# A change to a kernel

A Trainium2 kernel in Tile for eight cores. Each change is traced through the code before it is run; then its result is given, and at the end why.

## The inputs

From the reference program:

~~~python
kernel_name = 'mk_xattn_ffn_d1_seqx_r4_061976'
~~~

The reference program's inputs, by name, type and shape, before any split over the cores:

~~~text
x: bfloat16 [8, 256, 512]
ctx_2048: bfloat16 [8, 256, 512]
L0_xattn_Wq: bfloat16 [512, 512]
L0_xattn_Wk: bfloat16 [128, 512]
L0_xattn_Wv: bfloat16 [128, 512]
L0_xattn_Wfc: bfloat16 [512, 512]
L0_xattn_bfc: bfloat16 [512]
L0_ffn_gate_weight: bfloat16 [8, 512]
L0_ffn_gate_w: bfloat16 [8, 352, 512]
L0_ffn_up_w: bfloat16 [8, 352, 512]
L0_ffn_down_w: bfloat16 [8, 512, 352]
L0_ffn_sh_gate_w: bfloat16 [704, 512]
L0_ffn_sh_up_w: bfloat16 [704, 512]
L0_ffn_sh_down_w: bfloat16 [512, 704]
~~~

## The kernel

This version passes the check below.

~~~python
from contextlib import ExitStack
import concourse.bass as bass
import concourse.tile as tile
from concourse import mybir
from concourse.libnrt import PhysicalAddress, get_dma_mask_from_physical, logical_to_physical_core_id
from concourse.masks import make_identity
from concourse.kernels.custom_comms.operand import DstId, remote_transfer
BF = mybir.dt.bfloat16
F32 = mybir.dt.float32
ALU = mybir.AluOpType
ACT = mybir.ActivationFunctionType
AX = mybir.AxisListType
ENG = mybir.EngineType
GROUPS = [list(range(8))]
ALL = ("core_a", "core_b", "hbm")
P = 128
FC = [(0, 128), (128, 128), (256, 96)]
OVER = 1e34
VMAX = 1e3
SHIFT = 180.0
NK = 32
LIMIT = 64
PIECES = [(0, 1, 4, 0, 2), (1, 4, 8, 0, 1), (2, 4, 8, 1, 2)]
def input_shard_spec():
    return {
        "x": (ALL, None, None),
        "ctx_2048": (ALL, None, None),
        "L0_ffn_gate_w": (ALL, None, None),
        "L0_ffn_up_w": (ALL, None, None),
        "L0_ffn_down_w": (ALL, None, None),
        "L0_ffn_sh_gate_w": ("hbm", ("core_a", "core_b")),
        "L0_ffn_sh_up_w": ("hbm", ("core_a", "core_b")),
        "L0_ffn_sh_down_w": (("core_a", "core_b"), "hbm"),
    }
def _mask(arm, r):
    first = arm.logical - arm.logical % 8
    src, dst = (logical_to_physical_core_id(first + i, arm.node_id_4, trn_type="TRN2") for i in (r, 0))
    return src, dst, get_dma_mask_from_physical(src, dst)
def kernel(tc: tile.TileContext, ins: dict, outs: list) -> None:
    nc = tc.nc
    out = outs[0]
    x, ctx = ins["x"], ins["ctx_2048"]
    V, S, G, T = nc.vector, nc.scalar, nc.gpsimd, nc.tensor
    ORDERED = {ENG.PE, ENG.DVE, ENG.Activation}
    with ExitStack() as es:
        big = es.enter_context(tc.sbuf_pool(name="big", bufs=1))
        work = es.enter_context(tc.sbuf_pool(name="work", bufs=2))
        sEp = es.enter_context(tc.sbuf_pool(name="sE", bufs=8))
        stage = es.enter_context(tc.sbuf_pool(name="stage", bufs=1))
        st0_cm = tc.sbuf_pool(name="st0", bufs=1)
        st0 = st0_cm.__enter__()
        xs = big.tile([P, 2, 512], BF, name="xs")
        cs = st0.tile([P, 2, 512], BF, name="cs")
        wk = st0.tile([P, 512], BF, name="wk")
        wq = st0.tile([P, 4, 512], BF, name="wq")
        rx = big.tile([P, 8192], BF, name="rx")
        every = rx[:].rearrange("p (r t d) -> p r t d", r=8, t=2)
        wfc = rx[:, 0:2048].rearrange("p (a d) -> p a d", a=4)
        gw = rx[:, 2048:3584].rearrange("p (a d) -> p a d", a=3)
        uw = rx[:, 3584:5120].rearrange("p (a d) -> p a d", a=3)
        dw = rx[:, 5120:6528].rearrange("p (a d) -> p a d", a=4)
        sgu = stage.tile([P, 2, 3, 128], BF, name="sgu")
        sd = rx[:, 6528:6880]
        wv = rx[:, 6880:7392]
        bfcB = rx[:, 7392:7904]
        bfc = stage.tile([1, 512], BF, name="bfc")
        rw = stage.tile([8, 512], BF, name="rw")
        wqr = ins["L0_xattn_Wq"].rearrange("(a p) d -> p a d", p=P)
        nc.sync.dma_start(out=xs[:], in_=x[0].rearrange("(t p) d -> p t d", p=P))
        nc.scalar.dma_start(out=wk[:], in_=ins["L0_xattn_Wk"][:, :])
        nc.scalar.dma_start(out=cs[:], in_=ctx[0].rearrange("(t p) d -> p t d", p=P))
        nc.sync.dma_start(out=wq[:, 0:2], in_=wqr[:, 0:2])
        nc.sync.dma_start(out=wq[:, 2:4], in_=wqr[:, 2:4])
        nc.sync.dma_start(out=wv, in_=ins["L0_xattn_Wv"][:, :])
        for w, nm in enumerate(("L0_ffn_sh_gate_w", "L0_ffn_sh_up_w")):
            nc.sync.dma_start(out=sgu[:, w, 0:2, :], in_=ins[nm][0:256, :].rearrange("(a p) d -> p a d", p=P))
            nc.sync.dma_start(out=sgu[:96, w, 2, :], in_=ins[nm][256:352, :])
        nc.sync.dma_start(out=sd, in_=ins["L0_ffn_sh_down_w"][:, :])
        for wt_, nm in ((gw, "L0_ffn_gate_w"), (uw, "L0_ffn_up_w")):
            nc.sync.dma_start(out=wt_[:, 0:2, :], in_=ins[nm][0, 0:256].rearrange("(a p) d -> p a d", p=P))
        nc.sync.dma_start(out=dw, in_=ins["L0_ffn_down_w"][0].rearrange("(a p) f -> p a f", p=P))
        for wt_, nm in ((gw, "L0_ffn_gate_w"), (uw, "L0_ffn_up_w")):
            nc.sync.dma_start(out=wt_[:96, 2, :], in_=ins[nm][0, 256:352])
        nc.sync.dma_start(out=wfc, in_=ins["L0_xattn_Wfc"].rearrange("(a p) d -> p a d", p=P))
        nc.sync.dma_start(out=rw[:], in_=ins["L0_ffn_gate_weight"][:, :])
        nc.sync.dma_start(out=bfc[:], in_=ins["L0_xattn_bfc"][:].unsqueeze(0))
        nc.sync.dma_start(out=bfcB, in_=ins["L0_xattn_bfc"][:].partition_broadcast(P))
        dummy = st0.tile([P, 512], BF, name="dummy")
        identt = big.tile([P, P], BF, name="ident")
        ident = identt[:]
        Kp = big.tile([P, 8, 256], BF, name="Kp")
        KB = big.tile([P, 8, 4, NK], BF, name="KB")
        Qaug = big.tile([P, 2, 32, 32], BF, name="Qaug")
        selK = st0.tile([P, 8, 4, 32], BF, name="selK")
        shA = stage.tile([P, 1088], BF, name="shA")
        exA = [stage.tile([P, 8 * fn + 512], BF, name=f"exA{j}") for j, (f0, fn) in enumerate(FC)]
        V1 = big.tile([P, 2, 8, 17], BF, name="V1")
        nhalf = big.tile([P, 1], F32, name="nhalf")
        biasK = big.tile([P, 1], F32, name="biasK")
        V.memset(dummy[:], 0.0)
        G.memset(shA[:, 960:1088].bitcast(F32), 0.0)
        make_identity(nc, ident)
        G.memset(nhalf[:], -0.5)
        G.memset(selK[:].rearrange("p a b c -> p (a b c)").bitcast(F32), 0.0)
        G.memset(Qaug[:].rearrange("p a b c -> p (a b c)").bitcast(F32), 0.0)
        G.memset(Qaug[:, :, :, 17], SHIFT)
        ln, stats_done = {}, [False, False]
        def ln_stats(src, t, name):
            st = work.tile([P, 6], F32, name=name + "st")
            mv = work.tile([P, 2], F32, name=name + "mv")
            ve = work.tile([P, 1], F32, name=name + "ve")
            rs = work.tile([P, 1], F32, name=name + "rs")
            ln[name, t] = (mv, rs)
            V.bn_stats(out=st[:], in_=src)
            yield
            V.bn_aggr(out=mv[:], in_=st[:])
            yield
            V.tensor_scalar_add(ve[:], mv[:, 1:2], 1e-5)
            G.tensor_tensor(out=rs[:], in0=ve[:], in1=nhalf[:], op=ALU.pow)
        def evac(o, i, eng, scale=None):
            if eng == "v":
                if scale is None:
                    V.tensor_copy(o, i)
                else:
                    V.tensor_scalar_mul(o, i, scale)
            elif eng == "g":
                G.tensor_copy(o, i)
            elif scale is None:
                S.copy(o, i)
            else:
                S.mul(o, i, scale)
        xn = st0.tile([P, 2, 512], BF, name="xn")
        xnT = st0.tile([P, 4, 256], BF, name="xnT")
        cT = stage.tile([P, 4, 256], BF, name="cT")
        wkT = st0.tile([P, 4, P], BF, name="wkT")
        wvT = stage.tile([P, 4, P], BF, name="wvT")
        wqT = st0.tile([P, 4, 512], BF, name="wqT")
        kT = st0.tile([P, 256], BF, name="kT")
        wfcT = big.tile([P, 4, 512], BF, name="wfcT")
        rwT = big.tile([P, 4, 8], BF, name="rwT")
        a_sh = big.tile([P, 8, 1088], BF, name="a_sh")
        a_ex = [big.tile([P, 8, 8 * fn + 512], BF, name=f"a_ex{j}") for j, (f0, fn) in enumerate(FC)]
        QM0 = big.tile([P, 2, 8, 128], BF, name="QM0")
        cc_cm = tc.collective(replica_groups=GROUPS, sems=4,
                              shared_outs=[a_sh[:], a_ex[0][:], a_ex[1][:], a_ex[2][:]])
        cc = cc_cm.__enter__()
        sems = cc.sems
        arrivals = []
        def arrive():
            sem, inc, dst = arrivals.pop(0)
            cc.wait_inc(sem, inc, acquire=[dst])
        def bcast(i, dst, src):
            inc = cc.remote_dma_broadcast_einops(dst, src, remote_sem=sems[i], repeat="R p f -> S p R f")
            arrivals.append((sems[i], inc, dst))
        def tr4(pool, src, dst, n_in=P, n_out=P, eng="v", scale=None, name="ptr"):
            pt = pool.tile([P, 4, 128], BF, name=name)
            for k in range(4):
                T.transpose(pt[:n_out, k, 0:n_in], src(k), identt[:n_in, 0:n_in])
            yield
            evac(dst, pt[:n_out, :, 0:n_in], eng, scale)
        def run(g):
            for _ in g:
                pass
        def rows(w, *idx):
            return lambda k: w[idx + (slice(k * 128, (k + 1) * 128),)]
        def qtr(pool, t, c0, n, dst, name="pf", eng="v"):
            pt = pool.tile([P, 4, 128], BF, name=name)
            for c in range(n):
                T.transpose(pt[:, c, :], Qaug[:, t, 4 * (c0 + c):4 * (c0 + c) + 4, :].rearrange("p h s -> p (h s)"), ident)
            yield
            evac(dst, pt[:, 0:n, :], eng)
        SC = {"v": "v", "a": "a", "g": "v"}
        def f_sgu(pool, g):
            pt = pool.tile([P, 2, 352], BF, name="ptr")
            for w in range(2):
                for j, (f0, fn) in enumerate(FC):
                    T.transpose(pt[:, w, f0:f0 + fn], sgu[:fn, w, j, :], identt[:fn, 0:fn])
            yield
            evac(shA[:, 0:704].rearrange("p (w f) -> p w f", w=2), pt[:], g)
        def f_sd(pool, g):
            pt = pool.tile([P, 3, 128], BF, name="ptr")
            for j, (f0, fn) in enumerate(FC):
                T.transpose(pt[:fn, j, :], sd[:, f0:f0 + fn], ident)
            yield
            evac(shA[:, 704:960].rearrange("p (a d) -> p a d", a=2), pt[:, 0:2, :], "a", 0.5)
            evac(shA[:96, 960:1088], pt[:96, 2, :], "a", 0.5)
            bcast(0, a_sh[:], shA[:])
        with tc.psum_pool(name="ps0", bufs=3) as ps0, tc.psum_pool(name="psj", bufs=4) as psj, \
                tc.psum_pool(name="psd", bufs=1) as psd, tc.manual_schedule(engines=ORDERED):
            pd = psd.tile([P, 512], F32, name="pd")
            for _ in range(7):
                T.matmul(pd[:], dummy[:, 0:128], dummy[:], start=True, stop=True)
            V.memset(KB[:], 0.0)
            g0, g1 = ln_stats(xs[:, 0, :], 0, "ln1"), ln_stats(xs[:, 1, :], 1, "ln1")
            next(g0), next(g1)
            tk = tr4(ps0, rows(wk, slice(None)), wkT[:])
            next(tk)
            next(g0), next(g1)
            run(g0)
            V.tensor_copy(selK[:, :, :, 0:16], ident.rearrange("p (c d) -> p c d", c=8).unsqueeze(2).to_broadcast([P, 8, 4, 16]))
            run(tk)
            run(g1)
            tc0 = tr4(ps0, rows(cs, slice(None), 0), cT[:, :, 0:128], eng="a")
            tc1 = tr4(ps0, rows(cs, slice(None), 1), cT[:, :, 128:256])
            next(tc0), next(tc1)
            run(tc0), run(tc1)
            V.tensor_reduce(out=biasK[:], in_=ident.rearrange("p (r s) -> p r s", s=32)[:, :, 16:18],
                            op=ALU.add, axis=AX.XY, negate=True)
            V.tensor_scalar(xn[:, 0, :], xs[:, 0, :], ln["ln1", 0][0][:, 0:1], ln["ln1", 0][1][:], ALU.subtract, ALU.mult)
            tq = [tr4(ps0, rows(wq, slice(None), a), wqT[:, :, a * 128:(a + 1) * 128], eng="aava"[a]) for a in range(4)]
            next(tq[0])
            kps = psj.tile([P, 512], F32, name="pj")
            for k in range(4):
                T.matmul(kps[:, 0:256], wkT[:, k, :], cT[:, k, :], start=(k == 0), stop=(k == 3))
            run(tq[0])
            V.tensor_copy(kT[:], kps[:, 0:256])
            next(tq[1])
            V.tensor_scalar(xn[:, 1, :], xs[:, 1, :], ln["ln1", 1][0][:, 0:1], ln["ln1", 1][1][:], ALU.subtract, ALU.mult)
            run(tq[1])
            tx = [tr4(ps0, rows(xn, slice(None), t), xnT[:, :, t * 128:(t + 1) * 128], eng="v") for t in range(2)]
            next(tx[0])
            run(tx[0])
            def kproj(i):
                kp2 = psj.tile([P, 2, 256], F32, name="pj")
                for j in range(2):
                    T.matmul(kp2[:, j, :], selK[:, 2 * i + j, :, :].rearrange("p r s -> p (r s)"), kT[:], start=True, stop=True)
                if i % 2:
                    V.tensor_scalar_add(Kp[:, 2 * i:2 * i + 2, :], kp2[:], biasK[:])
                else:
                    S.activation(Kp[:, 2 * i:2 * i + 2, :], kp2[:], ACT.Identity, bias=biasK[:])
            kproj(0)
            next(tq[2])
            kproj(1)
            next(tq[3])
            run(tq[3])
            run(tq[2])
            next(tx[1])
            run(tx[1])
            sh = f_sgu(ps0, "a")
            next(sh)
            kproj(2)
            kproj(3)
            run(sh)
            for r in range(4):
                sl = slice(32 * r, 32 * r + 17)
                V.tensor_copy(KB[sl, :, r, :], Kp[sl, :, 0:NK])
            def qproj(t, eng):
                qps = psj.tile([P, 512], F32, name="pj")
                for k in range(4):
                    T.matmul(qps[:], xnT[:, k, t * 128:(t + 1) * 128], wqT[:, k, :], start=(k == 0), stop=(k == 3))
                evac(Qaug[:, t, :, 0:16], qps[:].rearrange("p (h d) -> p h d", d=16), eng)
            qproj(0, "a")
            run(f_sd(ps0, "a"))
            run(qtr(ps0, 0, 0, 4, QM0[:, 0, 0:4, :], name="ptr"))
            qproj(1, "a")
            run(qtr(ps0, 0, 4, 4, QM0[:, 0, 4:8, :], name="ptr"))
        G.memset(V1[:], 1.0)
        G.memset(exA[2][:, 768:1280].bitcast(F32), 0.0)
        st0_cm.__exit__(None, None, None)
        mid = es.enter_context(tc.sbuf_pool(name="mid", bufs=1))
        sA = es.enter_context(tc.sbuf_pool(name="sA", bufs=2))
        onesm = mid.tile([P, P], BF, name="onesm")
        ltri = mid.tile([P, P], BF, name="ltri")
        iotai = mid.tile([P, P], mybir.dt.int32, name="iotai")
        iota1 = mid.tile([P, P], BF, name="iota1")
        iota8 = mid.tile([P, 8], F32, name="iota8")
        gsb = mid.tile([P, 2, 8], F32, name="gsb")
        att = mid.tile([P, 2, 512], BF, name="att")
        attT = mid.tile([P, 4, 256], BF, name="attT")
        xsT = mid.tile([P, 4, 256], BF, name="xsT")
        xb = mid.tile([P, 2, 512], F32, name="xb")
        x1 = mid.tile([P, 2, 512], F32, name="x1")
        h = mid.tile([P, 2, 512], BF, name="h")
        hT = mid.tile([P, 4, 256], BF, name="hT")
        oh = mid.tile([P, 2, 8, 64], BF, name="oh")
        ohw = mid.tile([P, 2, 8, 64], BF, name="ohw")
        ohT = mid.tile([P, 2, 4, P], BF, name="ohT")
        hs = [mid.tile([P, 4, 512], BF, name=f"hs{t}") for t in range(2)]
        wg = mid.tile([P, 2, 4, 8], BF, name="wg")
        wg32 = mid.tile([P, 4, 8], F32, name="wg32")
        bfcT = mid.tile([P, 4], BF, name="bfcT")
        L0 = mid.tile([P, 2, 8], F32, name="L0")
        nsg = mid.tile([P, 8], F32, name="nsg")
        wt = mid.tile([P, 2, 8], BF, name="wt")
        Mb = mid.tile([P, 2, 8], BF, name="Mb")
        cnt = mid.tile([P, 2, 9], mybir.dt.int32, name="cnt")
        vmx = mid.tile([P, 1], F32, name="vmx")
        over = mid.tile([P, 2, 3], BF, name="over")
        cnt8 = mid.tile([P, 1], mybir.dt.int32, name="cnt8")
        smx = mid.tile([P, 2, 3], F32, name="smx")
        fin = mid.tile([P, 2, 512], BF, name="fin")
        def tables():
            G.memset(onesm[:], 1.0)
            G.memset(ltri[:], 1.0)
            G.affine_select(out=ltri[:], in_=ltri[:], compare_op=ALU.is_gt, fill=0.0, base=0, pattern=[[1, P]], channel_multiplier=-1)
            G.iota(iotai[:], [[1, P]], base=0, channel_multiplier=0)
            G.tensor_scalar_add(iota1[:], iotai[:], 1.0)
            G.tensor_copy(iota8[:], iotai[:, 0:8])
            G.memset(gsb[:], -3e38)
            for t in range(2):
                G.tensor_tensor(out=xb[:, t, :], in0=xs[:, t, :], in1=bfcB, op=ALU.add)
            G.memset(rx[:, 7904:8192].bitcast(F32), 0.0)
            for c0 in (3072, 4608):
                G.memset(rx[96:128, c0:c0 + 512].bitcast(F32), 0.0)
        tables()
        def f_v(pool, t):
            vps = pool.tile([P, 512], F32, name="pf")
            for k in range(4):
                T.matmul(vps[:, 0:128], cT[:, k, t * 128:(t + 1) * 128], wvT[:, k, :], start=(k == 0), stop=(k == 3))
            yield
            evac(V1[:, t, :, 0:16], vps[:, 0:128].rearrange("p (g d) -> p g d", g=8), "v")
        fills = [lambda p, g: tr4(p, rows(wv, slice(None)), wvT[:], eng=g, name="pf"),
                 lambda p, g: f_v(p, 0), lambda p, g: f_v(p, 1),
                 ]
        def f_gate(pool, j, fn, w, off, g):
            v = exA[j][:, 0:8 * fn].rearrange("p (k w f) -> p k w f", k=4, w=2)
            return tr4(pool, lambda k: w[:fn, j, k * 128:(k + 1) * 128], v[:, :, off, :], n_in=fn, eng=g, name="pf")
        def f_down(pool, j, f0, fn, g):
            yield from tr4(pool, lambda k: dw[:, k, f0:f0 + fn],
                           exA[j][:fn, 8 * fn:8 * fn + 512].rearrange("p (k f) -> p k f", k=4), n_out=fn, eng=SC[g], scale=0.5, name="pf")
            bcast(1 + j, a_ex[j][:], exA[j][:])
        for j, (f0, fn) in enumerate(FC):
            fills += [lambda p, g, j=j, fn=fn: f_gate(p, j, fn, gw, 0, g), lambda p, g, j=j, fn=fn: f_gate(p, j, fn, uw, 1, g),
                      lambda p, g, j=j, f0=f0, fn=fn: f_down(p, j, f0, fn, g)]
        def f_bfcT(pool, g):
            pt = pool.tile([P, 512], F32, name="pf")
            for k in range(4):
                T.matmul(pt[:, k:k + 1], bfc[0:1, k * 128:(k + 1) * 128], onesm[0:1, 0:1], start=True, stop=True)
            yield
            evac(bfcT[:], pt[:, 0:4], "v")
        def f_wg(pool, g):
            pt = pool.tile([P, 512], F32, name="pf")
            ptv = pt[:, 0:32].rearrange("p (i e) -> p i e", i=4)
            for i in range(4):
                for a in range(4):
                    T.matmul(ptv[:, i, :], wfc[:, a, i * 128:(i + 1) * 128], rwT[:, a, :], start=(a == 0), stop=(a == 3))
            yield
            V.tensor_copy(wg32[:], ptv)
            G.tensor_copy(wg[:, 0], wg32[:])
            G.tensor_tensor(out=wg[:, 1], in0=wg32[:], in1=wg[:, 0], op=ALU.subtract)
        def f_L0(pool, g):
            pt = pool.tile([P, 512], F32, name="pf")
            for k in range(4):
                T.matmul(pt[:, 16:24], onesm[:], rwT[:, k, :], start=(k == 0), stop=(k == 3))
            for t in range(2):
                for k in range(4):
                    T.matmul(pt[:, 8 * t:8 * t + 8], xsT[:, k, t * 128:(t + 1) * 128], rwT[:, k, :], start=(k == 0), stop=False)
                for k in range(4):
                    T.matmul(pt[:, 8 * t:8 * t + 8], bfcT[:, k:k + 1].to_broadcast([P, P]), rwT[:, k, :], start=False, stop=(k == 3))
            yield
            V.tensor_copy(L0[:], pt[:, 0:16].rearrange("p (t e) -> p t e", t=2))
            V.tensor_scalar_mul(nsg[:], pt[:, 16:24], -1.0)
        fills += [lambda p, g, a=a: tr4(p, rows(wfc, slice(None), a), wfcT[:, :, a * 128:(a + 1) * 128], eng=g, name="pf") for a in range(4)]
        fills += [lambda p, g: tr4(p, rows(rw, slice(None)), rwT[:], n_in=8, eng=g, name="pf"), f_bfcT,
                  lambda p, g: tr4(p, rows(xs, slice(None), 0), xsT[:, :, 0:128], eng=g, name="pf"),
                  lambda p, g: tr4(p, rows(xs, slice(None), 1), xsT[:, :, 128:256], eng=g, name="pf"), f_wg, f_L0]
        def chain_a(t, pool, name, eng):
            ta = tr4(pool, rows(att, slice(None), t), attT[:, :, t * 128:(t + 1) * 128], eng=eng, name=name)
            next(ta)
            yield "x"
            run(ta)
            yield "x"
            pp = pool.tile([P, 512], F32, name=name)
            for k in range(4):
                T.matmul(pp[:], attT[:, k, t * 128:(t + 1) * 128], wfcT[:, k, :], start=(k == 0), stop=(k == 3))
            lg = pool.tile([P, 512], F32, name=name)
            for k in range(4):
                for p in range(2):
                    T.matmul(lg[:, 0:8], attT[:, k, t * 128:(t + 1) * 128], wg[:, p, k, :],
                             start=(k == 0 and p == 0), stop=(k == 3 and p == 1))
            yield "x"
            V.tensor_tensor(out=x1[:, t, :], in0=pp[:], in1=xb[:, t, :], op=ALU.add)
            z1 = work.tile([P, 8], F32, name="z1")
            V.tensor_tensor(out=z1[:], in0=lg[:, 0:8], in1=L0[:, t, :], op=ALU.add)
            yield
            yield from ln_stats(x1[:, t, :], t, "ln2")
            stats_done[t] = True
            mv, rs = ln["ln2", t]
            z = work.tile([P, 8], F32, name="z")
            ln["z", t] = z
            V.scalar_tensor_tensor(out=z[:], in0=nsg[:], scalar=mv[:, 0:1], in1=z1[:], op0=ALU.mult, op1=ALU.add)
        def chain_pre(t, pool, name, e0, e1):
            yield from chain_a(t, pool, name, e0)
            yield "x"
            yield "x"
            make_h(t, V)
            cb = chain_b(t)
            next(cb)
            yield "x"
            yield "x"
            th = tr4(pool, rows(h, slice(None), t), hT[:, :, t * 128:(t + 1) * 128], eng=e1, name=name)
            next(th)
            yield "x"
            run(th)
            overflow(t)
            yield from cb
        def chain_post(t, pool, name, e1):
            r = rank(t, pool, name)
            next(r)
            yield "x"
            onehot(t, next(r))
            yield "x"
            for k in range(4):
                g = gather(t, k, pool, name, e1[k])
                next(g)
                yield "x"
                run(g)
            yield "x"
            ts = slotsT(t, pool, name, "v")
            next(ts)
            yield "x"
            run(ts)
        def make_h(t, eng):
            mv, rs = ln["ln2", t]
            eng.tensor_scalar(h[:, t, :], x1[:, t, :], mv[:, 0:1], rs[:], ALU.subtract, ALU.mult)
        def chain_b(t):
            mv, rs = ln["ln2", t]
            z = ln["z", t]
            V.tensor_reduce(out=gsb[:, t, 0:4], in_=z[:].rearrange("p (g e) -> p g e", e=2), op=ALU.max, axis=AX.X)
            yield
            g8 = work.tile([P, 8], F32, name="g8")
            V.max(out=g8[:], in_=gsb[:, t, :])
            yield
            pen = work.tile([P, 4], F32, name="pen")
            V.tensor_scalar(pen[:], gsb[:, t, 0:4], g8[:, 1:2], -1e30, ALU.is_lt, ALU.mult)
            le = work.tile([P, 8], F32, name="le")
            V.tensor_scalar(le[:], z[:], g8[:, 0:1], rs[:], ALU.subtract, ALU.mult)
            ex = work.tile([P, 8], F32, name="ex")
            sm = work.tile([P, 1], F32, name="sm")
            S.activation(ex[:], le[:], ACT.Exp, accum_out=sm[:])
            yield
            me = work.tile([P, 8], F32, name="me")
            V.tensor_tensor(out=me[:].rearrange("p (g e) -> p g e", e=2), in0=z[:].rearrange("p (g e) -> p g e", e=2),
                            in1=pen[:].unsqueeze(2).to_broadcast([P, 4, 2]), op=ALU.add)
            yield
            M = work.tile([P, 8], F32, name="Ma")
            for i in range(2):
                m8 = work.tile([P, 8], F32, name=f"m8{i}")
                V.max(out=m8[:], in_=me[:])
                yield
                ix = work.tile([P, 8], mybir.dt.uint32, name=f"ix{i}")
                V.max_index(out=ix[:], in_max=m8[:], in_values=me[:])
                yield
                ixf = work.tile([P, 1], F32, name=f"ixf{i}")
                V.tensor_copy(ixf[:], ix[:, 0:1])
                yield
                if i == 0:
                    V.tensor_scalar(M[:], iota8[:], ixf[:], None, ALU.is_equal)
                    rsm = work.tile([P, 1], F32, name="rsm")
                    V.reciprocal(rsm[:], sm[:])
                    yield
                    me2 = work.tile([P, 8], F32, name="me2")
                    V.scalar_tensor_tensor(out=me2[:], in0=M[:], scalar=-2e30, in1=me[:], op0=ALU.mult, op1=ALU.add)
                    me = me2
                    yield
                else:
                    V.scalar_tensor_tensor(out=Mb[:, t, :], in0=iota8[:], scalar=ixf[:], in1=M[:], op0=ALU.is_equal, op1=ALU.add)
                    yield
            V.scalar_tensor_tensor(out=wt[:, t, :], in0=ex[:], scalar=rsm[:], in1=Mb[:, t, :], op0=ALU.mult, op1=ALU.mult)
        def rank(t, pool, name):
            rk = pool.tile([P, 512], F32, name=name)
            T.matmul(rk[:, 0:8], ltri[:], Mb[:, t, :], start=True, stop=True)
            T.matmul(rk[:, 8:16], onesm[:], Mb[:, t, :], start=True, stop=True)
            T.matmul(rk[:, 16:19], onesm[:], over[:, t, :], start=True, stop=True)
            yield
            rp = work.tile([P, 8], BF, name="rp")
            V.scalar_tensor_tensor(out=rp[:], in0=rk[:, 0:8], scalar=1.0, in1=Mb[:, t, :], op0=ALU.add, op1=ALU.mult)
            V.tensor_scalar(cnt[:, t, 0:8], rk[:, 8:16], 1.0, 64.0, ALU.max, ALU.min)
            V.tensor_reduce(out=cnt[:, t, 8:9], in_=rk[:, 8:19], op=ALU.max, axis=AX.X)
            yield rp
        def overflow(t):
            V.tensor_copy(smx[:, t, 2:3], vmx[:])
            V.tensor_scalar(over[:, t, :], smx[:, t, :], OVER, 256.0, ALU.is_gt, ALU.mult)
        def onehot(t, rp):
            V.tensor_tensor(out=oh[:, t], in0=iota1[:, 0:64].unsqueeze(1).to_broadcast([P, 8, 64]),
                            in1=rp[:].unsqueeze(2).to_broadcast([P, 8, 64]), op=ALU.is_equal)
            G.tensor_tensor(out=ohw[:, t], in0=oh[:, t], in1=wt[:, t, :].unsqueeze(2).to_broadcast([P, 8, 64]), op=ALU.mult)
        def gather(t, k, pool, name, eng):
            pg = pool.tile([P, 512], F32, name=name)
            T.matmul(pg[:], h[:, t, k * 128:(k + 1) * 128], oh[:, t].rearrange("p e s -> p (e s)"), start=True, stop=True)
            yield
            evac(hs[t][:, k, :], pg[:], eng)
        def slotsT(t, pool, name, eng):
            ohf = ohw[:, t].rearrange("p e s -> p (e s)")
            return tr4(pool, lambda k: ohf[:, k * 128:(k + 1) * 128], ohT[:, t], eng=eng, name=name)
        with tc.psum_pool(name="psT", bufs=1) as psT,                 tc.psum_pool(name="psO", bufs=1) as psO, tc.psum_pool(name="psF", bufs=3) as psF:
            Es, ovs, QM1 = {}, {}, {}
            def stA(i):
                t, c = divmod(2 * i, 8)
                sp = psF.tile([P, 2, 4, NK], F32, name="pf")
                for j in range(2):
                    T.matmul(sp[:, j], QM0[:, t, c + j, :], KB[:, c + j], start=True, stop=True)
                V.reduce_max(out=Qaug[:, t, 4 * c:4 * c + 8, 16], in_=sp[:].rearrange("p j r k -> p (j r) k"), axis=AX.X)
            def stB(i):
                t, c = divmod(2 * i, 8)
                QM1[i] = work.tile([P, 2, 128], BF, name="QM1", bufs=3)
                return qtr(psF, t, c, 2, QM1[i][:])
            def stC(i):
                t, c = divmod(2 * i, 8)
                sts = [psT.tile([P, 2, 2, 128], F32, name=f"st{r}") for r in range(4)]
                for j in range(2):
                    for kt in range(2):
                        for r in range(4):
                            sl = slice(32 * r, 32 * r + 32)
                            T.matmul(sts[r][:, j, kt, :], Kp[sl, c + j, kt * 128:(kt + 1) * 128], QM1[i][sl, j, :],
                                     start=True, stop=True)
                for r in range(4):
                    E = sEp.tile([P, 2, 2, 128], BF, name="E")
                    S.activation(E[:], sts[r][:], ACT.Exp, scale=0.25)
                    Es[i, r] = E
            def stD(i):
                t, c = divmod(2 * i, 8)
                if c % 4 == 0:
                    ovs[i // 2] = psO.tile([P, 16, 17], F32, name="ov")
                ov = ovs[i // 2]
                for r in range(4):
                    E = Es.pop((i, r))
                    for j in range(2):
                        for kt in range(2):
                            T.matmul(ov[:, 4 * ((c + j) % 4) + r, :], E[:, j, kt, :], V1[:, kt, c + j, :],
                                     start=(kt == 0), stop=(kt == 1))
                if c % 4 == 2:
                    rc = work.tile([P, 16], F32, name="rc")
                    V.reciprocal(rc[:], ov[:, :, 16])
                    V.tensor_reduce(out=smx[:, t, c // 4:c // 4 + 1], in_=ov[:, :, 16], op=ALU.max, axis=AX.X)
                    V.tensor_tensor(out=att[:, t, (c // 4) * 256:(c // 4) * 256 + 256].rearrange("p (h d) -> p h d", d=16),
                                    in0=ov[:, :, 0:16], in1=rc[:].unsqueeze(2).to_broadcast([P, 16, 16]), op=ALU.mult)
            def f_vmx(pool, g):
                V.tensor_reduce(out=vmx[:], in_=V1[:].rearrange("p a b c -> p (a b c)"), op=ALU.max, axis=AX.X, apply_absolute_value=True)
                V.tensor_scalar_mul(vmx[:], vmx[:], OVER / VMAX)
                yield
            c0 = chain_pre(0, psF, "pf", "v", "a")
            fills.append(f_vmx)
            fills.insert(3, lambda p, g: qtr(p, 1, 0, 4, QM0[:, 1, 0:4, :], eng=g))
            fills.insert(9, lambda p, g: qtr(p, 1, 4, 4, QM0[:, 1, 4:8, :], eng=g))
            def fill(engs):
                for g in engs:
                    if fills:
                        run(fills.pop(0)(psF, g))
            def adv(nd=3):
                for _ in range(nd):
                    if next(c0, "x") == "x":
                        return
            def step(i):
                late = i >= LATE
                if i + 1 < 8:
                    stA(i + 1)
                if i < 8:
                    stC(i)
                if i >= 1:
                    stD(i - 1)
                if late:
                    adv()
                fill("va")
                if late:
                    adv()
                if i + 1 < 8:
                    b = stB(i + 1)
                    next(b)
                    run(b)
                if late:
                    adv()
                fill("vvvv")
                if late:
                    adv()
                    adv()
            LATE = 5
            with tc.manual_schedule(engines={ENG.PE, ENG.Pool}):
                stA(0)
                run(stB(0))
                for i in range(5):
                    step(i)
            with tc.manual_schedule(engines={ENG.Pool}):
                for i in range(5, 9):
                    step(i)
            assert not fills
            run(c0)
        def silu_mul(b):
            gv, uv = (x_[:, 0:384] for x_ in b)
            th = sA.tile([P, 384], F32, name="th")
            S.activation(th[:], gv, ACT.Tanh, scale=0.5)
            yield
            sl = sA.tile([P, 384], F32, name="sl")
            V.scalar_tensor_tensor(out=sl[:], in0=th[:], scalar=1.0, in1=gv, op0=ALU.add, op1=ALU.mult)
            a = sA.tile([P, 384], BF, name="a", bufs=3)
            V.tensor_tensor(out=a[:], in0=uv, in1=sl[:], op=ALU.mult)
            yield a
        def shared_gu(t, hb, b):
            for j in range(3):
                for w in range(2):
                    c0 = w * 352 + j * 128
                    for k in range(4):
                        T.matmul(b[w][:, j * 128:(j + 1) * 128], a_sh[:, 2 * k + hb, c0:c0 + 128], hT[:, k, t * 128:(t + 1) * 128],
                                 start=(k == 0), stop=(k == 3))
        def shared_down(hb, a, acc_, first):
            for j, (f0, fn) in enumerate(FC):
                T.matmul(acc_[:], a[:fn, j * 128:(j + 1) * 128], a_sh[:fn, hb::2, 704 + j * 128:832 + j * 128],
                         start=(first and j == 0), stop=False)
        def pair_gu(t, q, b, sr=None):
            for ei in range(2):
                e = 2 * q + ei
                for j, (f0, fn) in enumerate(FC):
                    for w in range(2):
                        for k in range(4):
                            c0 = k * 2 * fn + w * fn
                            o = b[w][:, (2 * j + ei) * 64:(2 * j + ei) * 64 + 64]
                            i_ = hs[t][:, k, e * 64:(e + 1) * 64]
                            if sr is not None:
                                o, i_ = o.shape_from_register(sr[e]), i_.shape_from_register(sr[e])
                            T.matmul(o, a_ex[j][:, e, c0:c0 + P], i_, start=(k == 0), stop=(k == 3))
        def pair_down(q, a, y):
            for j, (f0, fn) in enumerate(FC):
                for ei in range(2):
                    T.matmul(y[64 * ei:64 * ei + 64, :], a[:fn, (2 * j + ei) * 64:(2 * j + ei) * 64 + 64],
                             a_ex[j][:fn, 2 * q + ei, 8 * fn:8 * fn + 512], start=(j == 0), stop=(j == 2))
        def pair_scatter(t, q, y, acc_, eng, last):
            ys = sA.tile([P, 512], BF, name="ys")
            evac(ys[:], y[:], eng)
            yield
            T.matmul(acc_[:], ohT[:, t, q, :], ys[:], start=False, stop=last)
        with tc.psum_pool(name="psA", bufs=1) as psA, tc.psum_pool(name="psY", bufs=3) as psY, \
                tc.psum_pool(name="psG", bufs=1) as psG, tc.manual_schedule(engines={ENG.Pool}):
            acc = [psA.tile([P, 512], F32, name="acc")]
            gu = [[psG.tile([P, 512], F32, name=f"gu{b}{w}") for w in range(2)] for b in range(2)]
            for b in gu:
                for w in range(2):
                    T.matmul(b[w][:], Kp[:, 0, 0:128], Qaug[:, 0, 0:16, :].rearrange("p h s -> p (h s)"), start=True, stop=True)
            sr = [T.shape_register(e) for e in range(8)]
            def counts(t):
                _, regs = nc.values_load_multi_w_load_instructions(cnt[0:1, t, 0:8], engines=[ENG.PE], min_val=1, max_val=64,
                                                                   skip_runtime_bounds_check_because="clamped to 1..64 when written")
                for i in range(2):
                    T.move_shape(sr[4 * i:4 * i + 4], [[(1, v)] for v in regs[4 * i:4 * i + 4]])
            def chain1():
                yield from chain_pre(1, psY, "py", "v", "a")
                yield "x"
                yield from chain_post(1, psY, "py", "vava")
            c0, c1 = chain_post(0, psY, "py", "vava"), chain1()
            def adv(nd=3):
                for c in (c0, c1):
                    for _ in range(nd):
                        if next(c, "x") == "x":
                            break
            units = [(t, kind, q) for t in range(2) for kind, n in (("s", 2), ("p", 4)) for q in range(n)]
            N = len(units)
            flag = None
            gs, sc = {}, {}
            for n in range(N + 2):
                if n == 0:
                    arrive()
                if n == 2:
                    run(c0)
                    while not stats_done[1] and next(c1, "end") != "end":
                        pass
                    while arrivals:
                        arrive()
                    cc_cm.__exit__(None, None, None)
                    cc = es.enter_context(tc.collective(replica_groups=GROUPS, sems=3, shared_outs=[every]))
                if n < N:
                    t, kind, q = units[n]
                    if (kind, q) == ("p", 0):
                        run((c0, c1)[t])
                        if t == 1:
                            V.tensor_reduce(out=cnt8[:], in_=cnt[:, :, 8], op=ALU.max, axis=AX.X)
                            flag = nc.values_load(cnt8[0:1, :], min_val=0, max_val=1 << 20,
                                                  skip_runtime_bounds_check_because="a sum of counts")
                        counts(t)
                    b = gu[n % 2]
                    if kind == "s":
                        shared_gu(t, q, b)
                    else:
                        pair_gu(t, q, b, sr)
                    gs[n] = silu_mul(b)
                    next(gs[n])
                if 0 <= n - 1 < N:
                    a = next(gs[n - 1])
                adv()
                if n - 2 in sc:
                    for _ in sc.pop(n - 2):
                        pass
                    t2, kind2, q2 = units[n - 2]
                    if q2 == 3:
                        V.tensor_tensor(out=fin[:, t2, :], in0=acc[t2][:], in1=x1[:, t2, :], op=ALU.add)
                        acc.append(psA.tile([P, 512], F32, name="acc") if t2 == 0 else None)
                adv()
                if 0 <= n - 1 < N:
                    t1, kind1, q1 = units[n - 1]
                    if kind1 == "s":
                        shared_down(q1, a, acc[t1], q1 == 0)
                    else:
                        y = psY.tile([P, 512], F32, name="py")
                        pair_down(q1, a, y)
                        sc[n - 1] = pair_scatter(t1, q1, y, acc[t1], "a", q1 == 3)
                        next(sc[n - 1])
                adv()
        def general():
            with tc.psum_pool(name="gS", bufs=1) as gS, tc.psum_pool(name="gT", bufs=2) as gT,                     tc.psum_pool(name="gO", bufs=1) as gO, tc.psum_pool(name="gF", bufs=1) as gF:
                for i in range(16):
                    t, c = divmod(i, 8)
                    for r in range(4):
                        sl = slice(32 * r, 32 * r + 32)
                        sp = gS.tile([P, 512], F32, name=f"gs{r}")
                        T.matmul(sp[:, 0:256], QM0[sl, t, c, :], Kp[sl, c, :], start=True, stop=True)
                        V.reduce_max(out=Qaug[:, t, 4 * c + r:4 * c + r + 1, 16], in_=sp[:, 0:256], axis=AX.X)
                    qm = work.tile([P, 2, 128], BF, name="QM1", bufs=3)
                    run(qtr(gF, t, c, 1, qm[:, 0:1, :]))
                    if c % 4 == 0:
                        ov = gO.tile([P, 16, 17], F32, name="gov")
                    for r in range(4):
                        sl = slice(32 * r, 32 * r + 32)
                        st = gT.tile([P, 2, 128], F32, name="gst")
                        for kt in range(2):
                            T.matmul(st[:, kt, :], Kp[sl, c, kt * 128:(kt + 1) * 128], qm[sl, 0, :], start=True, stop=True)
                        E = sEp.tile([P, 2, 2, 128], BF, name="E")
                        S.activation(E[:, 0], st[:], ACT.Exp, scale=0.25)
                        for kt in range(2):
                            T.matmul(ov[:, 4 * (c % 4) + r, :], E[:, 0, kt, :], V1[:, kt, c, :], start=(kt == 0), stop=(kt == 1))
                    if c % 4 == 3:
                        rc = work.tile([P, 16], F32, name="rc")
                        V.reciprocal(rc[:], ov[:, :, 16])
                        V.tensor_tensor(out=att[:, t, (c // 4) * 256:(c // 4) * 256 + 256].rearrange("p (h d) -> p h d", d=16),
                                        in0=ov[:, :, 0:16], in1=rc[:].unsqueeze(2).to_broadcast([P, 16, 16]), op=ALU.mult)
            with tc.psum_pool(name="gA", bufs=1) as gA, tc.psum_pool(name="gY", bufs=3) as gY:
                acc = gA.tile([P, 512], F32, name="gacc")
                b = [gA.tile([P, 512], F32, name=f"ggu{w}") for w in range(2)]
                for t in range(2):
                    run(chain_a(t, gY, "gy", "v"))
                    make_h(t, V)
                    run(chain_b(t))
                    r = rank(t, gY, "gy")
                    next(r)
                    rpk = mid.tile([P, 8], BF, name=f"rpk{t}")
                    V.tensor_copy(rpk[:], next(r)[:])
                    run(tr4(gY, rows(h, slice(None), t), hT[:, :, t * 128:(t + 1) * 128], name="gy"))
                    for hb in range(2):
                        shared_gu(t, hb, b)
                        *_, a = silu_mul(b)
                        shared_down(hb, a, acc, hb == 0)
                    for lo in range(2):
                        if lo:
                            V.tensor_scalar_add(rpk[:], rpk[:], -64.0)
                        onehot(t, rpk)
                        for k in range(4):
                            run(gather(t, k, gY, "gy", "v"))
                        run(slotsT(t, gY, "gy", "v"))
                        for q in range(4):
                            pair_gu(t, q, b)
                            *_, a = silu_mul(b)
                            y = gY.tile([P, 512], F32, name="gy")
                            pair_down(q, a, y)
                            run(pair_scatter(t, q, y, acc, "v", lo == 1 and q == 3))
                    V.tensor_tensor(out=fin[:, t, :], in0=acc[:], in1=x1[:, t, :], op=ALU.add)
        with tc.If(flag > LIMIT):
            general()
        for arm in tc.SwitchCoreId([ENG.Pool]):
            rank = arm.logical % 8
            if rank:
                src_core, dst_core, mask = _mask(arm, rank)
                pa = PhysicalAddress.from_phys(dst_core)
                for i, r0, r1, t0, t1 in PIECES:
                    if r0 <= rank < r1:
                        cc.remote_dma_fused([remote_transfer(
                            dst_ids=[DstId(rid=pa.rid, pnc=pa.pnc)], dma_engine_mask=mask, remote_sem=cc.sems[i].sem,
                            src=fin[:, t0:t1, :], dst=every[:, rank, t0:t1, :])])
            else:
                cc.wait_entry_barrier(synchronizes=[every])
                for i, r0, r1, t0, t1 in PIECES:
                    n_inc = sum(bin(_mask(arm, r)[2]).count("1") for r in range(r0, r1))
                    cc.wait_inc(cc.sems[i], n_inc, acquire=[every[:, r0:r1, t0:t1, :]])
        nc.sync.dma_start(out=out[0].rearrange("(t p) d -> p t d", p=P), in_=fin[:])
        q = 0
        for i, r0, r1, t0, t1 in PIECES:
            for r in range(r0, r1):
                (nc.scalar, nc.sync)[q % 2].dma_start(out=out[r].rearrange("(t p) d -> p t d", p=P)[:, t0:t1], in_=every[:, r, t0:t1, :])
                q += 1
~~~

## The check

Each version is built for the chip and then run in the instruction-level simulator with its race detector on. The run must end, and the outputs must be finite and agree with the reference within bounds. A version can fail by a data race, a semaphore race, a deadlock, NaN or inf, wrong values, a read of memory that it has not written, or a refusal by the build. The simulator fills memory that was never written with NaN and refuses most reads of bytes that still belong to an earlier tile. Tile gives a tile its slot at its first write; tiles of one tag take their slots in the order in which the code first writes them, while other ready work may be reordered; a deadlock over slots is found when the kernel is built. The race detector takes semaphore waits and drains, with what follows from them, as order. Queue order serves between TensorE's matmuls and transposes, except in the row-tile case below; on another engine it does not order a compute instruction's write after an earlier compute instruction's read, whatever the distance. It also counts as data races, when nothing orders them, two engines on one PSUM bank and 32-partition quadrant, reads included; two matmuls from different row tiles of one tiling mode into one bank and quadrant; and two Pool instructions in which different Q7 cores both read or both write the same 16 partitions, the cores being counted from each operand's start partition. A wait on an engine's compute instruction covers its earlier compute instructions. Most reads of SBUF or PSUM bytes last written under another tensor's name are refused, padding included.

## Change 1, to the kernel above

~~~diff
--- before.py
+++ after.py
@@ -530,9 +530,10 @@
                 V.tensor_scalar_mul(vmx[:], vmx[:], OVER / VMAX)
                 yield
             c0 = chain_pre(0, psF, "pf", "v", "a")
-            fills.append(f_vmx)
-            fills.insert(3, lambda p, g: qtr(p, 1, 0, 4, QM0[:, 1, 0:4, :], eng=g))
-            fills.insert(9, lambda p, g: qtr(p, 1, 4, 4, QM0[:, 1, 4:8, :], eng=g))
+            ex2, fills[9:12] = fills[9:12], []
+            fills.insert(6, lambda p, g: qtr(p, 1, 0, 4, QM0[:, 1, 0:4, :], eng=g))
+            fills.insert(14, lambda p, g: qtr(p, 1, 4, 4, QM0[:, 1, 4:8, :], eng=g))
+            fills += [f_vmx] + ex2
             def fill(engs):
                 for g in engs:
                     if fills:
@@ -541,33 +542,34 @@
                 for _ in range(nd):
                     if next(c0, "x") == "x":
                         return
+            FILL = ["vvv", "vvvv", "vvvv", "vvvv", "vvvvv", "vvv", "vv", "", ""]
             def step(i):
-                late = i >= LATE
-                if i + 1 < 8:
-                    stA(i + 1)
+                def more():
+                    if i >= LATE:
+                        adv()
+                fs = list(FILL[i])
                 if i < 8:
                     stC(i)
+                if i + 1 < 8:
+                    run(stB(i + 1))
+                if i + 2 < 8:
+                    stA(i + 2)
+                if i == 0:
+                    fill(fs.pop(0))
+                    fill(fs.pop(0))
                 if i >= 1:
                     stD(i - 1)
-                if late:
-                    adv()
-                fill("va")
-                if late:
-                    adv()
-                if i + 1 < 8:
-                    b = stB(i + 1)
-                    next(b)
-                    run(b)
-                if late:
-                    adv()
-                fill("vvvv")
-                if late:
-                    adv()
-                    adv()
+                more()
+                while fs:
+                    fill(fs.pop(0))
+                    more()
+                more()
+                more()
             LATE = 5
             with tc.manual_schedule(engines={ENG.PE, ENG.Pool}):
                 stA(0)
                 run(stB(0))
+                stA(1)
                 for i in range(5):
                     step(i)
             with tc.manual_schedule(engines={ENG.Pool}):
~~~

### Trace

1. Hunk by hunk.
 - `ex2, fills[9:12] = fills[9:12], []`: moves three entries of the work list, which use `exA[2]`, `a_ex[2]` and tag `pf`.
 - The two `fills.insert` lines move to 6 and 14; these are the transposes that write `QM0[:, 1]`.
 - `fills += [f_vmx] + ex2`: puts the `vmx` reduction and, after it, the third expert chunk at the end.
 - `FILL`: per-step counts, all with engine `"v"`.
 - `step`: `stC(i)`, `stB(i+1)`, `stA(i+2)`, then `stD(i-1)` among fills and `adv`. It touches PSUM tags `st0..st3`, `ov`, `pf`, and SBUF `Qaug`, `QM1`, `E`.
 - `stA(1)` is added before the loop.

2. The list. Originally: 0 wvT, 1-2 `f_v`, 3-5 j=0, 6-8 j=1, 9-11 j=2, 12-15 wfcT, 16 rwT, 17 bfcT, 18-19 xsT, 20 wg, 21 L0, so 22 entries. The slice assignment evaluates its right side first, so `ex2` holds the j=2 gate, up and down, and 19 remain. After the inserts and the append: 0 wvT, 1-2 `f_v`, 3-5 j=0, 6 qtr(1,0), 7-9 j=1, 10-13 wfcT, 14 qtr(1,4), 15 rwT, 16 bfcT, 17-18 xsT, 19 wg, 20 L0, 21 vmx, 22-24 j=2. That is 25. `FILL` has 3+4+4+4+5+3+2 = 25 letters, and step 0 takes its three as two pops plus one. `assert not fills` holds.

3. Trips: step 0 runs 0-2, step 1 runs 3-6, step 2 runs 7-10, step 3 runs 11-14, step 4 runs 15-19, step 5 runs 20-22, step 6 runs 23-24.

4. Is `QM0[:, 1]` written before it is read? `stA(4)` has t=1, c=0 and now runs in step 2, before that step's fills; entry 6 ran in step 1. `stA(5)` reads c=2,3 of the same four. `stA(6)` reads c=4,5 in step 4 before its fills; entry 14 is the last fill of step 3. `stA(7)` follows in step 5. Each write precedes its read, the second by the last possible position.

5. Do those transposes see a clean slot 16 in `Qaug`? `QM0` must hold 0 there. Entry 6 reads heads 0-15 of t=1 in step 1, and `stA(4)` first writes slot 16 of heads 0-7 in step 2. Entry 14 reads heads 16-31 in step 3; by then only `stA(4)` and `stA(5)` have written, heads 0-15. Even a nonzero slot would be multiplied by -1 in `KB` row 16, so the order matters, and it is right.

6. Does `stB` follow its maximum? `stB(0)` follows `stA(0)`, `stB(1)` in step 0 follows the new `stA(1)`, and `stB(i+1)` in step i follows `stA(i+1)` of step i-1; the last is `stB(7)` in step 6 after `stA(7)` in step 5. `stC(i)` takes `QM1[i]` made in step i-1. `QM1` has three slots and at most two are live.

7. `V1`: `stD(0)` reads it in step 1. Entries 1 and 2 write its values in step 0, after entry 0 made `wvT`. The third fill of step 0 comes in the `while`, still before step 1. Column 16 comes from `G.memset(V1[:], 1.0)`, which is earlier in the code.

8. Slots under ordered TensorE, steps 0-4. `E` has 8 slots: `stC(i)` takes four, while those of i-1 await `stD(i-1)`; those of i-2 were read in step i-1. `st0..st3`: `stC(i)` waits on the exponentials of i-1, which depend on earlier matmuls only. `ov`: opened at c%4==0 and read out by the next `stD`, so `stD(2)` waits on vector work of `stD(1)`. Each `pf` tile of stA, stB and the fills is evacuated by work that needs no later matmul. No cycle.

9. Slots in steps 5-8, where `c0` holds tiles across yields. Step 5 makes six `adv` calls. The first writes the `att` transposes; entry 20 takes a second `pf`; the second call evacuates the first. Entry 21 uses no PSUM. The third call writes `pp` and `lg`, both held; entry 22 takes the third of three slots and frees it itself. The fourth call reads `pp` and `lg`. Peak is three, in code order, with each evacuation free to run. Step 6 begins with `stB(7)` while `c0` holds none; the `th` tile opens at call nine, after entries 23 and 24. Banks: 4+1+3 = 8, as before.

10. Producers for `c0`. `att[:, 0]` is completed by `stD(3)` in step 4. `wfcT` is done in step 3, `wg` in step 4. `L0` and `nsg` are entry 20, and the first read, `z1`, is at call four. `smx[:, 0, 0:2]` comes from `stD(1)` and `stD(3)`; `vmx` from entry 21; `overflow(0)` reads them at call ten, in step 6. `f_wg` needs wfcT and rwT (15), `f_L0` needs xsT and bfcT; both come after.

11. The delayed third broadcast. `arrivals` still fills in the order 0, 1, 2, 3, because j=2 remains last. `bcast(3)` now issues in step 6, still before `arrive()` at n=0 and the draining loop at n=2, so no core waits for an arrival ahead of its own send. `a_ex[2]` is read from unit 2 on, after the loop. Its zero padding, `exA[2][:, 768:1280]`, is set by a Pool memset above all the fills, and rows 0-95 are overwritten by entry 24.

12. Does `rx` survive until entries 22-24? They read `gw`, `uw` and `dw` inside `rx`, which becomes `every` only when the second collective opens at n=2, later in code. The memsets of `rx[96:128, ...]` touch rows outside the `:fn` of 96. Closed.

13. Bank conflicts: the reordered matmuls write `pf`, `st{r}` and `ov`, all in separate banks; row tiles r differ only across `st0..st3`. The short-contraction writes into `pf` (1 or 8 rows) start at partition 0, so no second row tile enters one bank. Moving evacuations from ScalarE to VectorE adds copies from PSUM to SBUF bf16, which the Trainium skill allows for VectorE reads.

14. Weighing: the riskiest new access is `stA(6)` reading `QM0[:, 1, 4:6]` two steps ahead; it is closed by `fills.insert(14, ...)` together with the four letters of step 3. No fault was found; the forecast is a pass, with small residual doubt over slot scheduling of `pf`.

Verdict before the run: it passes the check (chance of passing: 88 in 100).

### Result

The version passed the check.

## Why change 1 passed

A near version read memory that it had not written, or went out of bounds:

~~~text
concourse.bass_interp.WorkerFailure: Worker process crashed during simulation: 1 (exit code 1), 2 (exit code 1), 3 (exit code 1), 4 (exit code 1), 5 (exit code 1), 6 (exit code 1), 7 (exit code 1), 8 (exit code 1)
Worker 1 raised RuntimeError: Attempt to read data for sbuf tensor vmx_375 (id: 75) accessed memory that's uninitialized
(The other workers' errors are in this exception's `raised`, and on stderr.)
~~~

From that version to this one:

~~~diff
--- before.py
+++ after.py
@@ -531,7 +531,8 @@
                 yield
             c0 = chain_pre(0, psF, "pf", "v", "a")
-            fills.append(f_vmx)
-            fills.insert(3, lambda p, g: qtr(p, 1, 0, 4, QM0[:, 1, 0:4, :], eng=g))
-            fills.insert(7, lambda p, g: qtr(p, 1, 4, 4, QM0[:, 1, 4:8, :], eng=g))
+            ex2, fills[9:12] = fills[9:12], []
+            fills.insert(6, lambda p, g: qtr(p, 1, 0, 4, QM0[:, 1, 0:4, :], eng=g))
+            fills.insert(14, lambda p, g: qtr(p, 1, 4, 4, QM0[:, 1, 4:8, :], eng=g))
+            fills += [f_vmx] + ex2
             def fill(engs):
                 for g in engs:
@@ -542,5 +543,5 @@
                     if next(c0, "x") == "x":
                         return
-            FILL = ["vvv", "vvvv", "vvvv", "vvvv", "vvvv", "vv", "vv", "vvvv", ""]
+            FILL = ["vvv", "vvvv", "vvvv", "vvvv", "vvvvv", "vvv", "vv", "", ""]
             def step(i):
                 def more():
~~~

The place most likely to break is the list order against chain `c0`. `overflow(0)` copies `vmx` at the tenth `adv`. With "vvv" and "vv", steps 5 and 6 make 6 and 5 calls, so that copy stands in step 6. `fills += [f_vmx] + ex2` puts `f_vmx` at index 21, and `FILL` pops 20 to 22 in step 5, so its write stands first and Tile orders the copy after it. `f_wg` (19) and `f_L0` (20) likewise precede their reads at the third and fourth calls.

In the near version `fills.append(f_vmx)` gave index 24. Its `FILL` pops 19 entries through step 4, then 2, 2 and, of four letters, the last 2, so `f_vmx` ran in step 7, while 5 + 5 calls had placed the copy at the end of step 6. No earlier line writes `vmx`, hence the message's uninitialized read. By the same count `f_wg` (22) and `f_L0` (23) came too late as well. The message names `vmx`, likely because its copy waits on no producer and VectorE is not held in order in those steps.

The check fails most reads of memory that the version has not written, and Tile orders a read only after writes that stand earlier in the code. The transposes into `QM0[:, 1]` (6 and 14) also precede `stA(4)` and `stA(6)`.

On a chip. No chip run of this version is shown, and a pass in the simulator leaves that open.

The trace in hindsight. The forecast was right. Step 10 decided it: entry 21 in step 5 before `overflow(0)` at call ten in step 6, and `wg` and `L0` before calls three and four. There are two slips. In step 9: "Step 6 begins with `stB(7)`"; step 6 begins with `stC(6)`, then `stB(7)`; the `pf` peak of three is unaffected. In step 10, "`f_wg` needs wfcT" is false: its matmuls read `wfc`, which a DMA loads at the start, and `rwT`; the order found there still holds. Step 14 ranked `stA(6)` on `QM0` as riskiest; that order holds, since the letters of steps 0 to 3 total 15 and index 14 is the last of them. The pass settles the residual doubt over `pf` slots in the build, and no second fault was named.

To carry over. When work is moved within a list popped at per-step counts beside a generator, number the entries and the generator's calls, and check that each tile's producer is popped before the call that first reads it.
